# A change to a kernel

A Trainium2 kernel in raw Bass. Each change is traced through the code before it is run; then its result is given, and at the end why.

## The inputs

The reference program's inputs, by name, type and shape:

~~~text
x: float32 [3125, 256]
src: int32 [50000]
dst: int32 [50000]
L0_gnn_W1: float32 [256, 256]
L0_gnn_a1_src: float32 [4, 64]
L0_gnn_a1_dst: float32 [4, 64]
L0_gnn_b1: float32 [256]
L0_gnn_ln_g: float32 [256]
L0_gnn_ln_b: float32 [256]
L0_gnn_W2: float32 [256, 256]
L0_gnn_a2_src: float32 [1, 256]
L0_gnn_a2_dst: float32 [1, 256]
L0_gnn_b2: float32 [256]
L0_mix_ln1_g: float32 [256]
L0_mix_ln1_b: float32 [256]
L0_mix_Wx: float32 [256, 256]
L0_mix_bx: float32 [256]
L0_mix_Wq: float32 [32, 4]
L0_mix_Wk: float32 [32, 4]
L0_mix_Wv: float32 [32, 32]
L0_mix_Wo: float32 [256, 256]
L0_mix_bo: float32 [256]
L0_mix_ln2_g: float32 [256]
L0_mix_ln2_b: float32 [256]
L0_mix_W1: float32 [256, 1024]
L0_mix_b1: float32 [1024]
L0_mix_W2: float32 [1024, 256]
L0_mix_b2: float32 [256]
L0_ffn_Wg: float32 [256, 8]
L0_ffn_bg: float32 [8]
L0_ffn_bias: float32 [8]
L0_ffn_W1: float32 [8, 256, 512]
L0_ffn_b1: float32 [8, 512]
L0_ffn_W2: float32 [8, 512, 256]
L0_ffn_b2: float32 [8, 256]
~~~

## The kernel

This version passes the check below. Parts that the changes do not touch are left out, as marked.

~~~python
from contextlib import ExitStack, contextmanager
import concourse.bass as bass
from concourse import mybir
F32 = mybir.dt.float32
I32 = mybir.dt.int32
U32 = mybir.dt.uint32
ALU = mybir.AluOpType
ACT = mybir.ActivationFunctionType
AX = mybir.AxisListType
P = 128
N, C, E = 3125, 256, 50000
NT = -(-N // P)
NP = NT * P
LAST = N - (NT - 1) * P
LOOPS = 625
CC = C // P
HEADS1, HID = 4, C // 4
MH, DH, KR = 8, 32, 4
FF = 4 * C
FM = FF // P
EX, ED = 8, 512
FE = ED // P
EPS = 1e-5
SLOPE = 0.2
HALF = 4
# ... lines 26 to 32 left out
TR = TT // 4
# ... lines 34 to 41 left out
class Steps:
    def __init__(self, eng, sem):
        self.eng, self.sem, self.n, self.turn = eng, sem, 0, None
    def did(self, ins):
        ins.then_inc(self.sem, 1)
        self.n += 1
    def settle(self):
        self.eng.wait_ge(self.sem, self.n if self.turn is None else self.turn * self.per + self.n)
    def link(self, ins):
        self.did(ins)
        self.settle()
    @contextmanager
    def loop(self, count, per):
        n0 = self.n
        with self.eng.Fori(0, count) as i:
            self.turn, self.per = i, per
# ... lines 58 to 64 stand in the diff
            n = next(phases)
            return lambda name, shape, dt=F32: stack.enter_context(nc.sbuf_tensor(f"{name}_{n}", shape, dt))
        def sems(stack):
            taken = []
            def sem(name):
                taken.append(nc.alloc_semaphore(name=name))
                return taken[-1]
# ... lines 72 to 81 left out
        mixed = nc.dram_tensor("mixed", [NP, C], F32).ap()
# ... lines 83 to 96 left out
        with ExitStack() as layer:
            acc = alloc(layer)("acc1", [P, NT, C + HEADS1])
            wself = alloc(layer)("wself1", [P, NT, HEADS1])
# ... lines 100 to 105 left out
        with ExitStack() as layer:
            acc = alloc(layer)("acc2", [P, NT, C + 1])
            wself = alloc(layer)("wself2", [P, NT, 1])
# ... lines 109 to 114 left out
def node_phase(nc, a, k, alloc, sems, sorted_edges, table1, mixed):
    with ExitStack() as st:
        sb, sem = alloc(st), sems(st)
# ... lines 118 to 127 left out
        tl_i = sb("tl_i", [P, NT], I32)
        cur_slot = sb("cur_slot", [P, 2, HALF], I32)
# ... lines 130 to 137 stand in the diff
        a_row = sb("a_row", [P, 4, C])
        prod = sb("prod", [P, C])
# ... lines 140 to 143 left out
        b1_col = sb("mix_b1_col", [P, FM])
        bo_row, b2_row = sb("bo_row", [1, C]), sb("mix_b2_row", [1, C])
        w1, w2 = sb("mix_w1", [P, CC, FF]), sb("mix_w2", [P, FM, C])
# ... lines 147 to 154 left out
        ek = sb("ek", [P, QK])
        kv, kvr = sb("kv", [QK, C]), sb("kvr", [QK, 1])
# ... lines 157 to 163 stand in the diff
        def pt(name, shape):
# ... lines 165 to 171 stand in the diff
        counted, prefixed, slots_set = sem("counted"), sem("prefixed"), sem("slots_set")
        pool_copied, scattered = sem("pool_copied"), [sem(f"scattered{j}") for j in range(2 * HALF)]
        w_set, var_set, std_set = sem("w_set"), sem("var_set"), sem("std_set")
        hn_set, xcur_set, turned = sem("hn_set"), sem("xcur_set"), sem("turned")
        xnT_set, hnT_set, xmT_set = sem("xnT_set"), sem("hnT_set"), sem("xmT_set")
        h_done, xm_done, qkv_done = sem("h_done"), sem("xm_done"), sem("qkv_done")
        row_set, h_out, v_out, qk_out, tab_out = (sem(n) for n in ("row_set", "h_out", "v_out", "qk_out", "tab_out"))
        q_set, qexp_set, qsoft_set, kmax_set, kexp_set = (sem(n) for n in ("q_set", "qexp_set", "qsoft_set", "kmax_set", "kexp_set"))
        cur_set, qk_turned, qT_set, kv_done = (sem(n) for n in ("cur_set", "qk_turned", "qT_set", "kv_done"))
        kv_set, kv_turned, kvT_set, ko_done, ko_set = (sem(n) for n in ("kv_set", "kv_turned", "kvT_set", "ko_done", "ko_set"))
        qTcur_set, attn_done, fx_set = sem("qTcur_set"), sem("attn_done"), sem("fx_set")
        fn_set, fn_turned, fnT_set = sem("fn_set"), sem("fn_turned"), sem("fnT_set")
        ff_done, g_set, m_done, mix_set, mix_out = (sem(n) for n in ("ff_done", "g_set", "m_done", "mix_set", "mix_out"))
        full = (P - 1) * EC
        loads = 18
        with nc.Block() as block:
            @block.sync
            def _(sp):
# ... lines 190 to 221 left out
                sp.wait_ge(zeroed, 4)
                for h in range(MH):
                    c, r = h * DH // P, h * DH % P
                    for w, name, wide in ((wq, "Wq", KR), (wk, "Wk", KR), (wv, "Wv", DH)):
                        sp.dma_start(w[r:r + DH, c, h * wide:(h + 1) * wide], a["L0_mix_" + name]).then_inc(small_in, 16)
                sp.sem_inc(tab_out, 16)
                with sp.Fori(0, NT) as t:
                    sp.wait_ge(row_set, t + 1)
# ... lines 230 to 236 stand in the diff
            @block.gpsimd
            def _(pool):
# ... lines 239 to 242 left out
                own.did(pool.affine_select(out=ident[:], in_=ones[:], compare_op=ALU.is_equal, fill=0.0, base=0,
# ... lines 244 to 261 left out
                def half(i, y, again):
# ... lines 263 to 265 left out
                    at = i * 2 * HALF + y * HALF
# ... lines 267 to 282 left out
            def _(dve):
                own = Steps(dve, v_own)
                link = own.link
                def copy(dst, src):
                    return dve.tensor_scalar(dst, src, 1.0, None, ALU.mult)
# ... lines 288 to 323 left out
                for layer, w, heads in ((0, gat_w, HEADS1), (1, k["gat2_w"], 1)):
                    for side in range(2):
                        for c in range(CC):
                            link(dve.tensor_tensor(prod[:], w[:, c, 0:C], a_row[:, 2 * layer + side, :], ALU.mult))
                            link(dve.tensor_reduce(w[:, c, C + side * heads:C + (side + 1) * heads],
                                                   prod[:].rearrange("p (h d) -> p h d", h=heads), AX.X, ALU.add))
                dve.sem_inc(w_set, 1)
                def root(n):
                    dve.tensor_scalar(rstd[:], mv[:, :, 1], EPS, None, ALU.add).then_inc(var_set, 1)
                    dve.wait_ge(std_set, n)
                    link(dve.reciprocal(rstd[:], std[:]))
# ... lines 335 to 371 stand in the diff
                link(dve.tensor_reduce(kmax[:], kT[:, 0:N], AX.X, ALU.max))
                dve.tensor_scalar(kmax[:], kmax[:], -1.0, None, ALU.mult).then_inc(kmax_set, 1)
# ... lines 374 to 376 left out
                link(dve.tensor_tensor(q[:], q[:], qm[:].unsqueeze(3).to_broadcast([P, NT, MH, KR]), ALU.mult))
                dve.wait_ge(kexp_set, 1)
                dve.memset(kT[:, N:NP], 0.0).then_inc(qsoft_set, 1)
                with own.loop(NT, 0) as t:
                    dve.wait_ge(qk_turned, t + 2)
                    dve.wait_ge(kv_done, t + 1)
                    copy(qT[:, bass.ds(t * P, P)], ps_a[0:QK, 0:P]).then_inc(qT_set, 1)
# ... lines 384 to 386 left out
                dve.scalar_tensor_tensor(kv[:], ps_c[0:QK, 0:C], kvr[:, 0:1], headmask[:], ALU.mult, ALU.mult).then_inc(kv_set, 1)
                dve.wait_ge(kv_turned, 1)
# ... lines 389 to 410 stand in the diff
                    act.wait_ge(var_set, n + 1)
# ... lines 412 to 423 stand in the diff
                    act.activation(tile_of(h1, t), ps_c[:, 0:C], ACT.Copy).then_inc(h_out, 1)
                    act.activation(tile_of(es1, t), ps_c[:, C:C + HEADS1], ACT.Copy).then_inc(h_out, 1)
                    act.activation(tile_of(ed1, t), ps_c[:, C + HEADS1:C + 2 * HEADS1], ACT.Copy).then_inc(h_out, 1)
# ... lines 427 to 432 stand in the diff
                act.activation(kT[:, 0:N], kT[:, 0:N], ACT.Exp, bias=kmax[:, 0:1]).then_inc(kexp_set, 1)
                act.wait_ge(qsoft_set, 1)
                with act.Fori(0, NT) as t:
                    act.wait_ge(qk_turned, t + 1)
                    act.activation(qcur[:], q[:, bass.ds(t, 1)].rearrange("p o h r -> p (o h r)"), ACT.Copy).then_inc(cur_set, 1)
# ... lines 438 to 453 stand in the diff
                pe.matmul(ps_a[:, 0:NT], ones[:], cnt[:], start=True, stop=True).then_inc(prefixed, 1)
                pe.matmul(ps_b[:, 0:NT], below[:], cnt[:], start=True, stop=True).then_inc(prefixed, 1)
                pe.wait_ge(small_in, 16 * 3 * MH)
                pe.wait_ge(w_set, 1)
# ... lines 458 to 464 stand in the diff
                        pe.transpose(ps_a[:, c * P:(c + 1) * P], xcur[:, c * P:(c + 1) * P], ident[:])
# ... lines 466 to 471 stand in the diff
                        last = pe.matmul(ps_c[:, 0:C + 2 * HEADS1], xnT[:, c, :], gat_w[:, c, :], start=c == 0, stop=c == CC - 1)
                    last.then_inc(h_done, 1)
                    pe.wait_ge(hnT_set, 2 * t + 2)
                    for m in range(CC):
                        for c in range(CC):
# ... lines 477 to 482 stand in the diff
                    for c in range(CC):
                        pe.matmul(ps_e[:, 0:C], xmT[:, c, :], wv[:, c, :], start=c == 0, stop=c == CC - 1)
                    for c in range(CC):
                        pe.matmul(ps_f[:, P:P + QK], xmT[:, c, :], wq[:, c, :], start=c == 0, stop=c == CC - 1)
# ... lines 487 to 492 stand in the diff
                          skip_group_check=True).then_inc(kv_done, 1)
                with pe.Fori(0, NT) as t:
# ... lines 495 to 498 left out
                    pe.matmul(ps_c[0:QK, 0:C + 1], ek[:], tile_of(v1, t), start=False, stop=False,
# ... lines 500 to 507 left out
                for c in range(CC):
                    last = pe.matmul(ps_b[0:QK, 0:C], kvT[:, c, :], wo[:, c, :], start=c == 0, stop=c == CC - 1)
# ... lines 510 to 536 stand in the diff
        rows = sb("rows", [TR, 4, P, 2], I32)
        part = sb("part", [TR, 4, P], I32)
# ... lines 539 to 541 left out
        rows_in, own_s, rows_set, turned = sem("rows_in"), sem("tables_own"), sem("rows_set"), sem("tables_turned")
        rows_out = sem("rows_out")
        with nc.Block() as block:
# ... lines 545 to 553 left out
            def _(dve):
# ... lines 555 to 557 left out
                src, dst = rows[:, :, :, 0], rows[:, :, :, 1]
# ... lines 559 to 584 left out
def segment_max(nc, layer, H, k, es, ed, top_e, em, alloc, sems, src_row):
    with ExitStack() as st:
        sb, sem = alloc(st), sems(st)
# ... lines 588 to 601 left out
        ps_f = [st.enter_context(nc.psum_tensor(f"ps_f{y}_{layer}", [P, 512], F32)) for y in range(2)]
# ... lines 603 to 606 left out
        es_set, dst_set, spread_set, turned, best_set = s("es_set"), s("dst_set"), s("spread_set"), s("spread_turned"), s("best_set")
        picks_free = s("picks_free")
        src_rows = src_row.rearrange("(b n) -> b n", n=BATCH * P)
        with nc.Block() as block:
# ... lines 611 to 621 left out
            def _(dve):
# ... lines 623 to 644 left out
                def fold(b, between):
                    blocks = blocks_of(nc, mybir.EngineType.DVE, k, b)
                    for j in range(BATCH + 1):
# ... lines 648 to 652 left out
                        if j > 0:
                            at = top_e[:, bass.ds(blocks[j - 1], 1), :].rearrange("p o h -> p (o h)")
# ... lines 655 to 734 left out
def weighted_sum(nc, layer, H, k, em, es, acc, wself, table, alloc, sems, dst_row):
    with ExitStack() as st:
        sb, sem = alloc(st), sems(st)
# ... lines 738 to 750 left out
        ps_e = [st.enter_context(nc.psum_tensor(f"ps_e{y}_{layer}", [P, 512], F32)) for y in range(2)]
# ... lines 752 to 757 left out
        logit_set, w_set, msg_set, summed, added = s("logit_set"), s("w_set"), s("msg_set"), s("summed"), s("added")
        dst_rows = dst_row.rearrange("(b n) -> b n", n=BATCH * P)
        with nc.Block() as block:
# ... lines 761 to 786 left out
            def _(dve):
# ... lines 788 to 810 left out
                def add(b, between):
                    blocks = blocks_of(nc, mybir.EngineType.DVE, k, b)
                    for j in range(BATCH):
                        at = acc[:, bass.ds(blocks[j], 1), :].rearrange("p o c -> p (o c)")
# ... lines 815 to 868 left out
            def _(pe):
# ... lines 870 to 883 left out
                def step(i, y4):
# ... lines 885 to 887 left out
                    for j in range(BATCH):
# ... lines 889 to 892 left out
                        pe.wait_ge(added, BATCH * (b + 1) + j + 1)
                        pe.matmul(ps_o[:, j, 0:W], to_dst[:, y4, j, :], rows[:, y4, j, :], start=True, stop=True).then_inc(summed, 1)
                fetch(0, 0)
                with pe.Fori(0, NB // DEPTH) as i:
                    for y in range(DEPTH):
# ... lines 898 to 928 stand in the diff
        ps_t = st.enter_context(nc.psum_tensor("ps_t", [P, 512], F32))
        ps_h = st.enter_context(nc.psum_tensor("ps_h", [P, 512], F32))
        b_in, own_s, var_set, std_set, on_set = (sem(n) for n in ("mid_in", "mid_own", "mid_var", "mid_std", "on_set"))
        turned, rT_set, h_done, row_set, h_out, row_out = (sem(n) for n in ("mid_turned", "rT_set", "mid_h", "row2_set", "h2_out", "row2_out"))
        with nc.Block() as block:
            @block.sync
            def _(sp):
                sp.dma_start(bias_b[:], a["L0_gnn_b1"].partition_broadcast(P)).then_inc(b_in, 16)
# ... lines 937 to 940 left out
                with sp.Fori(0, NT) as t:
                    sp.wait_ge(row_set, t + 1)
                    sp.dma_start(table2[bass.ds(t * P, P), :], tabrow[:]).then_inc(row_out, 16)
                sp.wait_ge(row_out, 16 * (NT + 1))
            @block.vector
            def _(dve):
                own = Steps(dve, own_s)
                link = own.link
                link(dve.tensor_tensor(rden[:], acc[:, :, C:C + HEADS1], wself[:], ALU.add))
# ... lines 950 to 958 stand in the diff
                with own.loop(NT, 0) as t:
                    dve.wait_ge(turned, t + 1)
                    dve.tensor_scalar(hn[:], tile_of(h1, t), mv[:, bass.ds(t, 1), 0:1].rearrange("p o c -> p (o c)"),
                                      rstd[:, bass.ds(t, 1)], ALU.subtract, ALU.mult).then_inc(on_set, 1)
            @block.scalar
            def _(act):
                act.wait_ge(var_set, 1)
                act.activation(std[:], rstd[:], ACT.Sqrt).then_inc(std_set, 1)
# ... lines 967 to 980 left out
            def _(pe):
                pe.sem_inc(turned, 1)
                with pe.Fori(0, NT) as t:
# ... lines 984 to 986 left out
                    last.then_inc(turned, 1)
                    pe.wait_ge(rT_set, 2 * t + 2)
                    pe.wait_ge(h_out, 3 * t + 3)
                    for c in range(CC):
                        last = pe.matmul(ps_h[:, 0:C + 2], rT[:, c, :], gat_w[:, c, :], start=c == 0, stop=c == CC - 1)
                    last.then_inc(h_done, 1)
def experts(nc, a, k, acc, wself, alloc, sems, mixed, out):
# ... lines 994 to 1004 stand in the diff
        gate_rows = sb("gate_rows", [1, 2, EX])
        xT_cur = sb("xT_cur", [P, CC, P])
        lg, lg2 = sb("lg", [P, NT, EX]), sb("lg2", [P, NT, EX])
        eq, first, second, place = (sb(n, [P, NT, EX]) for n in ("eq", "first", "second", "place"))
        v0, v1, w0, w1_ = (sb(n, [P, NT]) for n in ("v0", "v1", "w0", "w1_"))
        c_cur, cT = sb("c_cur", [P, EX]), sb("cT", [EX, P])
        hT = sb("hT", [P, 2, FE, P])
        xT = acc[:].rearrange("p t c -> p (t c)")[:, 0:CC * NP].rearrange("p (c n) -> p c n", c=CC)
        ps_t = st.enter_context(nc.psum_tensor("ps_xt", [P, 512], F32))
# ... lines 1014 to 1025 stand in the diff
            def _(sp):
                sp.dma_start(bias_b[:], a["L0_gnn_b2"].partition_broadcast(P)).then_inc(S["small_in"], 16)
                sp.dma_start(wg[:], a["L0_ffn_Wg"].rearrange("(c p) n -> p c n", p=P)).then_inc(S["small_in"], 16)
                sp.dma_start(gate_rows[:, 0, :], a["L0_ffn_bg"].rearrange("(o n) -> o n", o=1)).then_inc(S["small_in"], 16)
                sp.dma_start(gate_rows[:, 1, :], a["L0_ffn_bias"].rearrange("(o n) -> o n", o=1)).then_inc(S["small_in"], 16)
                sp.dma_start(b2[:], a["L0_ffn_b2"]).then_inc(S["small_in"], 16)
# ... lines 1032 to 1048 stand in the diff
                sp.wait_ge(S["added"], (EX + 1) * NT + 2)
                sp.dma_start(out[(NT - 1) * P:N, :], r[0:LAST, NT - 1, :]).then_inc(S["stored"], 16)
                sp.wait_ge(S["stored"], 16 * NT)
            @block.vector
# ... lines 1053 to 1083 stand in the diff
                number = k["iota_row"][:, 0:EX].unsqueeze(1).to_broadcast([P, NT, EX])
                def largest(src, value, onehot):
                    link(dve.tensor_reduce(value[:], src[:], AX.X, ALU.max))
                    link(dve.tensor_tensor(eq[:], src[:], wide(value), ALU.is_equal))
                    link(dve.tensor_scalar(eq[:], eq[:], -float(EX), float(EX), ALU.mult, ALU.add))
                    link(dve.tensor_tensor(eq[:], eq[:], number, ALU.add))
                    link(dve.tensor_reduce(w0[:], eq[:], AX.X, ALU.min))
                    link(dve.tensor_tensor(onehot[:], number, wide(w0), ALU.is_equal))
# ... lines 1092 to 1103 left out
                dve.sem_inc(S["added"], 2)
                with own.loop(NT, 0) as t:
                    def add_to(pos):
                        dve.wait_ge(S["added"], (EX + 1) * t + pos + 2)
                    at = tile_of(r, t)
                    dve.wait_ge(S["c_turned"], t + 1)
                    dve.tensor_scalar(c_cur[:], tile_of(comb, t), 1.0, None, ALU.mult).then_inc(S["c_set"], 1)
                    for e in range(EX):
                        if e == 3:
                            dve.wait_ge(S["c_turned"], t + 2)
                            dve.tensor_copy(cT[:], ps_c[0:EX, 0:P]).then_inc(S["cT_set"], 1)
                        if e == 5:
                            dve.wait_ge(S["bias_done"], t + 1)
                            add_to(e)
                            dve.tensor_tensor(at, at, ps_t[:, 0:C], ALU.add).then_inc(S["added"], 1)
                        dve.wait_ge(S["w2_done"], EX * t + e + 3)
                        add_to(e + (e >= 5))
                        dve.scalar_tensor_tensor(at, ps_y[e % 2][:, 0:C], comb[:, bass.ds(t, 1), e:e + 1].rearrange("p o c -> p (o c)"),
# ... lines 1122 to 1127 stand in the diff
                with act.Fori(0, NT) as t:
                    act.wait_ge(S["turned"], t + 2)
                    act.activation(xT_cur[:].rearrange("p c n -> p (c n)"), ps_t[:, 0:C], ACT.Copy).then_inc(S["xT_set"], 1)
                    act.activation(xT[:, :, bass.ds(t * P, P)], ps_t[:, 0:C].rearrange("p (c n) -> p c n", c=CC),
                                   ACT.Copy).then_inc(S["xT_all"], 1)
                act.wait_ge(S["gap_set"], 1)
                act.activation(w1_[:], v1[:], ACT.Exp).then_inc(S["gap_exp"], 1)
                act.sem_inc(S["h_set"], 2 * FE)
                act.wait_ge(S["small_in"], 16 * (5 + EX))
                with act.Fori(0, NT) as t:
                    for e in range(EX):
                        act.wait_ge(S["w1_done"], EX * t + e + 1)
                        act.wait_ge(S["w2_done"], EX * t + e + 1)
                        for f in range(FE):
                            act.activation(hT[:, e % 2, f, :], ps_h[e % 2][:, f * P:(f + 1) * P], ACT.Relu,
                                           bias=b1_col[:, e * FE + f:e * FE + f + 1]).then_inc(S["h_set"], 1)
            @block.tensor
            def _(pe):
                pe.wait_ge(S["small_in"], 16 * (5 + EX))
                pe.sem_inc(S["turned"], 1)
                with pe.Fori(0, NT) as t:
                    pe.wait_ge(S["rn_set"], t + 1)
                    pe.wait_ge(S["xT_all"], t + 1)
                    for c in range(CC):
                        last = pe.transpose(ps_t[:, c * P:(c + 1) * P], hn[:, c * P:(c + 1) * P], k["ident"][:])
                    last.then_inc(S["turned"], 1)
                    pe.wait_ge(S["xT_set"], t + 1)
                    for c in range(CC):
                        pe.matmul(ps_c[:, 0:EX], xT_cur[:, c, :], wg[:, c, :], start=c == 0, stop=False)
                    for j in range(2):
                        last = pe.matmul(ps_c[:, 0:EX], k["ones"][0:1, :], gate_rows[:, j, :], start=False, stop=j == 1)
                    last.then_inc(S["lg_done"], 1)
                pe.wait_ge(S["comb_set"], 1)
                pe.wait_ge(S["xT_all"], NT + 1)
# ... lines 1162 to 1182 stand in the diff
                        if e == 3:
# ... lines 1184 to 1193 stand in the diff
def kernel(**inputs):
    import numpy as _np
# ... lines 1196 to 1208 left out
~~~

## The check

Each version is built for the chip and then run in the instruction-level simulator with its race detector on. The run must end, and the outputs must be finite and agree with the reference within bounds. A version can fail by a data race, a semaphore race, a deadlock, NaN or inf, wrong values, a read of memory that it has not written, or a refusal by the build. The simulator fills memory that was never written with NaN and refuses most reads of bytes that still belong to an earlier tile.

## Change 1, to the kernel above

~~~diff
--- before.py
+++ after.py
@@ -58,7 +58,7 @@
             yield i
             assert self.n - n0 == per, (self.n - n0, per)
         self.n, self.turn = n0 + per * count, None
-def build(nc, a, out, dbg=None):
+def build(nc, a, out):
     with ExitStack() as top:
         phases = iter(range(99))
         def alloc(stack):
@@ -130,8 +130,7 @@
         cur_pair = sb("cur_pair", [P, 2, HALF, 2], I32)
         scratch = sb("pool_scratch", [1, 1])
         xn = sb("xn", [P, NT, C])
-        stats, mv = sb("stats", [P, 6]), sb("mv", [P, NT, 2])
-        mv_t, tick = sb("mv_t", [P, 2]), sb("tick", [1, 1])
+        halves, gap, mv = sb("halves", [P, NT, 6]), sb("gap", [P, NT]), sb("mv", [P, NT, 2])
         std, rstd = sb("std", [P, NT]), sb("rstd", [P, NT])
         hn, xcur = sb("hn", [P, C]), sb("xcur", [P, C])
         gat_w = sb("gat1_w", [P, CC, C + 2 * HEADS1])
@@ -157,7 +156,7 @@
         headmask = sb("headmask", [QK, C])
         kvT = sb("kvT", [P, CC, QK])
         ko = sb("ko", [QK, C])
-        gT = sb("gT", [P, FM, P])
+        gT = sb("gT", [P, 2, FM, P])
         mixrow = sb("mixrow", [P, C])
         es1, ed1, h1 = k["es1"], k["ed1"], k["h1"]
         tabrow = sb("tabrow", [P, C + HEADS1])
@@ -165,7 +164,10 @@
             return st.enter_context(nc.psum_tensor(name, shape, F32))
         ps_a, ps_b, ps_c, ps_d = (pt(f"ps_{n}", [P, 512]) for n in "abcd")
         ps_e, ps_f = pt("ps_e", [P, 512]), pt("ps_f", [P, 512])
-        ps_g = pt("ps_g", [P, 2, 512])
+        ps_g, ps_g2 = pt("ps_g", [P, 512]), pt("ps_g2", [P, 512])
+        FB = 512 // P
+        ps_ff = ((ps_g, ps_g2), (ps_e, ps_f))
+        assert FM == 2 * FB and NT % 2 == 1
         edges_pad, consts, fill_set, fill_out = (sem(n) for n in ("edges_pad", "consts", "fill_set", "fill_out"))
         edges_in, x_in, w_in, small_in = (sem(n) for n in ("edges_in", "x_in", "w_in", "small_in"))
         zeroed, v_own = sem("zeroed"), sem("node_dve_own")
@@ -230,7 +232,7 @@
                     sp.dma_start(table1[bass.ds(t * P, P), :], tabrow[:]).then_inc(tab_out, 16)
                 sp.sem_inc(mix_out, 16)
                 with sp.Fori(0, NT) as t:
-                    sp.wait_ge(mix_set, t + 1)
+                    sp.wait_ge(mix_set, t + 2)
                     sp.dma_start(mixed[bass.ds(t * P, P), :], mixrow[:]).then_inc(mix_out, 16)
                 sp.wait_ge(tab_out, 16 * (NT + 1))
                 sp.wait_ge(mix_out, 16 * (NT + 1))
@@ -335,37 +337,46 @@
                 def normed(dst, t):
                     return dve.tensor_scalar(dst, tile_of(xn, t), mv[:, bass.ds(t, 1), 0:1].rearrange("p o c -> p (o c)"),
                                              rstd[:, bass.ds(t, 1)], ALU.subtract, ALU.mult)
-                def moments(t):
-                    own.did(dve.memset(tick[:], 0.0))
-                    link(dve.bn_stats(stats[:], tile_of(xn, t)))
-                    own.did(dve.memset(tick[:], 0.0))
-                    own.did(dve.bn_aggr(mv_t[:], stats[:]))
-                    own.settle()
-                    link(copy(tile_of(mv, t), mv_t[:]))
                 dve.wait_ge(x_in, 32)
                 dve.wait_ge(zeroed, 1)
-                with own.loop(NT, 5) as t:
-                    moments(t)
+                moments(dve, own, xn, halves, gap, mv)
                 root(1)
-                with own.loop(NT, 6) as t:
-                    link(normed(tile_of(xn, t), t))
-                    moments(t)
+                with own.loop(NT, 1) as t:
+                    own.did(normed(tile_of(xn, t), t))
+                own.settle()
+                moments(dve, own, xn, halves, gap, mv)
                 root(2)
                 dve.sem_inc(qk_out, 2)
-                with own.loop(NT, 0) as t:
+                def hn_of(t):
                     dve.wait_ge(turned, t + 1)
                     normed(hn[:], t).then_inc(hn_set, 1)
+                def hnT_of(t):
                     dve.wait_ge(turned, t + 2)
                     for c in range(CC):
                         dve.tensor_scalar(hnT[:, c, :], ps_b[:, c * P:(c + 1) * P], bias_cols[:, 0, c:c + 1],
                                           bias_cols[:, 1, c:c + 1], ALU.mult, ALU.add).then_inc(hnT_set, 1)
+                def xmT_of(t):
                     dve.wait_ge(xm_done, t + 1)
                     for c in range(CC):
                         dve.tensor_scalar(xmT[:, c, :], ps_d[:, c * P:(c + 1) * P], bias_cols[:, 2, c:c + 1],
                                           None, ALU.add).then_inc(xmT_set, 1)
+                def qk_of(t):
                     dve.wait_ge(qkv_done, t + 1)
                     copy(q[:, bass.ds(t, 1)].rearrange("p o h r -> p (o h r)"), ps_f[:, P:P + QK]).then_inc(qk_out, 1)
                     copy(kT[:, bass.ds(t * P, P)], ps_f[0:QK, 0:P]).then_inc(qk_out, 1)
+                hn_of(0)
+                hnT_of(0)
+                hn_of(1)
+                with dve.Fori(0, NT - 2) as t:
+                    xmT_of(t)
+                    hnT_of(t + 1)
+                    hn_of(t + 2)
+                    qk_of(t)
+                xmT_of(NT - 2)
+                hnT_of(NT - 1)
+                qk_of(NT - 2)
+                xmT_of(NT - 1)
+                qk_of(NT - 1)
                 dve.wait_ge(qk_out, 2 * NT + 2)
                 link(dve.tensor_reduce(qm[:], q[:], AX.X, ALU.max))
                 dve.tensor_tensor(q[:], q[:], qm[:].unsqueeze(3).to_broadcast([P, NT, MH, KR]), ALU.subtract).then_inc(q_set, 1)
@@ -389,22 +400,35 @@
                 dve.tensor_copy(kvT[:].rearrange("p c q -> p (c q)"), ps_a[:, 0:CC * QK]).then_inc(kvT_set, 1)
                 dve.wait_ge(ko_done, 1)
                 dve.tensor_copy(ko[:], ps_b[0:QK, 0:C]).then_inc(ko_set, 1)
-                with own.loop(NT, 5) as t:
-                    dve.wait_ge(attn_done, t + 1)
+                with dve.Fori(0, NT) as t:
+                    dve.wait_ge(attn_done, t + 2)
                     dve.tensor_tensor(tile_of(xn, t), ps_d[:, 0:C], tile_of(xn, t), ALU.add).then_inc(fx_set, 1)
-                    dve.wait_ge(fx_set, t + 2)
-                    moments(t)
+                dve.wait_ge(fx_set, NT + 1)
+                moments(dve, own, xn, halves, gap, mv)
                 root(3)
-                with own.loop(NT, 0) as t:
+                def fn_of(t):
                     dve.wait_ge(fn_turned, t + 1)
                     normed(hn[:], t).then_inc(fn_set, 1)
+                def fnT_of(t):
                     dve.wait_ge(fn_turned, t + 2)
                     for c in range(CC):
                         dve.tensor_scalar(hnT[:, c, :], ps_a[:, c * P:(c + 1) * P], bias_cols[:, 3, c:c + 1],
                                           bias_cols[:, 4, c:c + 1], ALU.mult, ALU.add).then_inc(fnT_set, 1)
-                    dve.wait_ge(m_done, t + 1)
+                def mix_of(t):
+                    dve.wait_ge(m_done, t + 3)
                     dve.wait_ge(mix_out, 16 * (t + 1))
                     dve.tensor_tensor(mixrow[:], ps_d[:, 0:C], tile_of(xn, t), ALU.add).then_inc(mix_set, 1)
+                fn_of(0)
+                for t in range(2):
+                    fnT_of(t)
+                    fn_of(t + 1)
+                with dve.Fori(0, NT - 3) as t:
+                    fnT_of(t + 2)
+                    fn_of(t + 3)
+                    mix_of(t)
+                fnT_of(NT - 1)
+                for t in range(NT - 3, NT):
+                    mix_of(t)
             @block.scalar
             def _(act):
                 for n in range(2):
@@ -412,12 +436,13 @@
                     act.activation(std[:], rstd[:], ACT.Sqrt).then_inc(std_set, 1)
                 act.sem_inc(h_out, 3)
                 act.sem_inc(v_out, 1)
-                with act.Fori(0, NT) as t:
+                def xcur_of(t):
                     act.wait_ge(hn_set, t + 1)
                     act.wait_ge(turned, t + 1)
                     act.activation(xcur[:], tile_of(xn, t), ACT.Copy).then_inc(xcur_set, 1)
-                    act.wait_ge(turned, t + 2)
+                def xnT_of():
                     act.activation(xnT[:].rearrange("p c n -> p (c n)"), ps_a[:, 0:C], ACT.Copy).then_inc(xnT_set, 1)
+                def outputs(t):
                     act.wait_ge(h_done, t + 1)
                     act.wait_ge(tab_out, 16 * (t + 1))
                     act.activation(tabrow[:], ps_c[:, 0:C + HEADS1], ACT.Copy).then_inc(row_set, 1)
@@ -427,6 +452,19 @@
                     act.wait_ge(qkv_done, t + 1)
                     act.activation(v1[:, bass.ds(t, 1), 0:C].rearrange("p o c -> p (o c)"), ps_e[:, 0:C],
                                    ACT.Copy).then_inc(v_out, 1)
+                xcur_of(0)
+                act.wait_ge(turned, 2)
+                xnT_of()
+                xcur_of(1)
+                with act.Fori(0, NT - 2) as t:
+                    act.wait_ge(turned, t + 3)
+                    xnT_of()
+                    xcur_of(t + 2)
+                    outputs(t)
+                act.wait_ge(turned, NT + 1)
+                xnT_of()
+                outputs(NT - 2)
+                outputs(NT - 1)
                 act.wait_ge(q_set, 1)
                 act.activation(q[:], q[:], ACT.Exp).then_inc(qexp_set, 1)
                 act.wait_ge(kmax_set, 1)
@@ -438,16 +476,21 @@
                     act.activation(kcur[:], kT[:, bass.ds(t * P, P)], ACT.Copy).then_inc(cur_set, 1)
                 act.wait_ge(qT_set, 2 * NT)
                 with act.Fori(0, NT) as t:
-                    act.wait_ge(fx_set, t + 1)
+                    act.wait_ge(attn_done, t + 1)
                     act.activation(qTcur[:], qT[:, bass.ds(t * P, P)], ACT.Copy).then_inc(qTcur_set, 1)
                 act.wait_ge(var_set, 3)
                 act.activation(std[:], rstd[:], ACT.Sqrt).then_inc(std_set, 1)
                 act.preload_act_table(ACT.Gelu)
-                with act.Fori(0, NT) as t:
+                def gelu(t, y):
                     act.wait_ge(ff_done, t + 1)
+                    act.wait_ge(m_done, t + 1)
                     for f in range(FM):
-                        act.activation(gT[:, f, :], ps_g[:].rearrange("p b n -> p (b n)")[:, f * P:(f + 1) * P], ACT.Gelu,
+                        act.activation(gT[:, y, f, :], ps_ff[y][f // FB][:, f % FB * P:(f % FB + 1) * P], ACT.Gelu,
                                        bias=b1_col[:, f:f + 1]).then_inc(g_set, 1)
+                with act.Fori(0, NT // 2) as i:
+                    for y in range(2):
+                        gelu(i * 2 + y, y)
+                gelu(NT - 1, 0)
             @block.tensor
             def _(pe):
                 pe.wait_ge(counted, 1)
@@ -458,7 +501,7 @@
                 pe.wait_ge(w_in, 16 * loads)
                 pe.wait_ge(slots_set, 1)
                 pe.sem_inc(turned, 1)
-                with pe.Fori(0, NT) as t:
+                def turn(t):
                     pe.wait_ge(hn_set, t + 1)
                     pe.wait_ge(xcur_set, t + 1)
                     for c in range(CC):
@@ -466,6 +509,7 @@
                     for c in range(CC):
                         last = pe.transpose(ps_b[:, c * P:(c + 1) * P], hn[:, c * P:(c + 1) * P], ident[:])
                     last.then_inc(turned, 1)
+                def h_and_xm(t):
                     pe.wait_ge(xnT_set, t + 1)
                     pe.wait_ge(h_out, 3 * t + 3)
                     for c in range(CC):
@@ -477,6 +521,7 @@
                             last = pe.matmul(ps_d[:, m * P:(m + 1) * P], wx[:, c, m * P:(m + 1) * P], hnT[:, c, :],
                                              start=c == 0, stop=c == CC - 1)
                     last.then_inc(xm_done, 1)
+                def qkv(t):
                     pe.wait_ge(xmT_set, 2 * t + 2)
                     pe.wait_ge(v_out, t + 1)
                     pe.wait_ge(qk_out, 2 * t + 2)
@@ -487,6 +532,13 @@
                     for c in range(CC):
                         last = pe.matmul(ps_f[0:QK, 0:P], wk[:, c, :], xmT[:, c, :], start=c == 0, stop=c == CC - 1)
                     last.then_inc(qkv_done, 1)
+                turn(0)
+                with pe.Fori(0, NT - 1) as t:
+                    h_and_xm(t)
+                    turn(t + 1)
+                    qkv(t)
+                h_and_xm(NT - 1)
+                qkv(NT - 1)
                 pe.sem_inc(qk_turned, 1)
                 pe.wait_ge(h_out, 3 * NT + 3)
                 pe.matmul(ps_c[0:QK, 0:C + 1], zrow[:, 0:QK], zrow[:], start=True, stop=False,
@@ -510,27 +562,53 @@
                 last.then_inc(ko_done, 1)
                 pe.wait_ge(ko_set, 1)
                 pe.sem_inc(fx_set, 1)
+                pe.sem_inc(attn_done, 1)
                 with pe.Fori(0, NT) as t:
                     pe.wait_ge(qTcur_set, t + 1)
+                    pe.wait_ge(fx_set, t + 1)
                     pe.matmul(ps_d[:, 0:C], qTcur[:], ko[:], start=True, stop=False)
                     pe.matmul(ps_d[:, 0:C], ones[0:1, :], bo_row[:], start=False, stop=True).then_inc(attn_done, 1)
-                pe.sem_inc(fn_turned, 1)
-                with pe.Fori(0, NT) as t:
+                pe.wait_ge(fx_set, NT + 1)
+                def turn_fn(t):
                     pe.wait_ge(fn_set, t + 1)
+                    pe.wait_ge(fnT_set, 2 * t + 2)
                     for c in range(CC):
                         last = pe.transpose(ps_a[:, c * P:(c + 1) * P], hn[:, c * P:(c + 1) * P], ident[:])
                     last.then_inc(fn_turned, 1)
-                    pe.wait_ge(fnT_set, 2 * t + 2)
+                def up(t, y):
+                    pe.wait_ge(fnT_set, 2 * t + 4)
+                    pe.wait_ge(g_set, FM * (t + 1))
                     for f in range(FM):
                         for c in range(CC):
-                            last = pe.matmul(ps_g[:].rearrange("p b n -> p (b n)")[:, f * P:(f + 1) * P],
+                            last = pe.matmul(ps_ff[y][f // FB][:, f % FB * P:(f % FB + 1) * P],
                                              w1[:, c, f * P:(f + 1) * P], hnT[:, c, :], start=c == 0, stop=c == CC - 1)
                     last.then_inc(ff_done, 1)
-                    pe.wait_ge(g_set, FM * (t + 1))
+                def down(t, y):
+                    pe.wait_ge(g_set, FM * (t + 3))
+                    pe.wait_ge(mix_set, t + 1)
                     pe.matmul(ps_d[:, 0:C], ones[0:1, :], b2_row[:], start=True, stop=False)
                     for f in range(FM):
-                        last = pe.matmul(ps_d[:, 0:C], gT[:, f, :], w2[:, f, :], start=False, stop=f == FM - 1)
+                        last = pe.matmul(ps_d[:, 0:C], gT[:, y, f, :], w2[:, f, :], start=False, stop=f == FM - 1)
                     last.then_inc(m_done, 1)
+                pe.sem_inc(fn_turned, 1)
+                pe.sem_inc(fnT_set, 2)
+                pe.sem_inc(g_set, 2 * FM)
+                pe.sem_inc(mix_set, 1)
+                pe.sem_inc(m_done, 2)
+                turn_fn(0)
+                up(0, 0)
+                turn_fn(1)
+                with pe.Fori(0, (NT - 3) // 2) as i:
+                    for y in range(2):
+                        up(i * 2 + y + 1, 1 - y)
+                        turn_fn(i * 2 + y + 2)
+                        down(i * 2 + y, y)
+                up(NT - 2, 1)
+                turn_fn(NT - 1)
+                down(NT - 3, 0)
+                up(NT - 1, 0)
+                down(NT - 2, 1)
+                down(NT - 1, 0)
 def edge_tables(nc, k, alloc, sems, sorted_edges, dst_row, src_row):
     with ExitStack() as st:
         sb, sem = alloc(st), sems(st)
@@ -898,31 +976,36 @@
                         step(i, y)
 def tile_of(t3, t):
     return t3[:, bass.ds(t, 1), :].rearrange("p o c -> p (o c)")
-def aggregate(dve, own, H, h1, acc, wself, bias_b, part, t):
+def aggregate(dve, own, H, h1, acc, wself, bias_b):
     link = own.link
-    heads = [P, H, C // H]
     def by_head(ap):
-        return ap.rearrange("p (h d) -> p h d", h=H)
-    wide = lambda w: tile_of(w, t).unsqueeze(2).to_broadcast(heads)
-    link(dve.tensor_tensor(by_head(part[:]), by_head(tile_of(h1, t)), wide(wself[0]), ALU.mult))
-    link(dve.tensor_tensor(part[:], part[:], acc[:, bass.ds(t, 1), 0:C].rearrange("p o c -> p (o c)"), ALU.add))
-    link(dve.tensor_tensor(by_head(part[:]), by_head(part[:]), wide(wself[1]), ALU.mult))
-    link(dve.tensor_tensor(tile_of(h1, t), part[:], bias_b[:], ALU.add))
-def moments(dve, own, src, t, tick, stats, mv_t, mv):
-    own.did(dve.memset(tick[:], 0.0))
-    own.link(dve.bn_stats(stats[:], tile_of(src, t)))
-    own.did(dve.memset(tick[:], 0.0))
-    own.did(dve.bn_aggr(mv_t[:], stats[:]))
+        return ap.rearrange("p t (h d) -> p t h d", h=H)
+    def wide(w):
+        return w[:].unsqueeze(3).to_broadcast([P, NT, H, C // H])
+    link(dve.tensor_tensor(by_head(h1[:]), by_head(h1[:]), wide(wself[0]), ALU.mult))
+    link(dve.tensor_tensor(h1[:], h1[:], acc[:, :, 0:C], ALU.add))
+    link(dve.tensor_tensor(by_head(h1[:]), by_head(h1[:]), wide(wself[1]), ALU.mult))
+    link(dve.tensor_tensor(h1[:], h1[:], bias_b[:].unsqueeze(1).to_broadcast([P, NT, C]), ALU.add))
+def moments(dve, own, src, halves, gap, mv):
+    with own.loop(NT, 1) as t:
+        own.did(dve.bn_stats(tile_of(halves, t), tile_of(src, t)))
     own.settle()
-    own.link(dve.tensor_scalar(tile_of(mv, t), mv_t[:], 1.0, None, ALU.mult))
+    mean, var = mv[:, :, 0], mv[:, :, 1]
+    own.did(dve.tensor_tensor(gap[:], halves[:, :, 1], halves[:, :, 4], ALU.subtract))
+    own.did(dve.tensor_tensor(mean, halves[:, :, 1], halves[:, :, 4], ALU.add))
+    own.link(dve.tensor_tensor(var, halves[:, :, 2], halves[:, :, 5], ALU.add))
+    own.did(dve.tensor_scalar(mean, mean, 0.5, None, ALU.mult))
+    own.did(dve.tensor_scalar(var, var, 1.0 / C, None, ALU.mult))
+    own.link(dve.tensor_tensor(gap[:], gap[:], gap[:], ALU.mult))
+    own.link(dve.scalar_tensor_tensor(var, gap[:], 0.25, var, ALU.mult, ALU.add))
 def between_layers(nc, a, k, acc, wself, alloc, sems, table2):
     with ExitStack() as st:
         sb, sem = alloc(st), sems(st)
         h1, gat_w = k["h1"], k["gat2_w"]
-        bias_b, part, hn = sb("gnn_b1_b", [P, C]), sb("part", [P, C]), sb("on", [P, C])
+        bias_b, hn = sb("gnn_b1_b", [P, C]), sb("on", [P, C])
         g_col, b_col = sb("g_col", [P, CC]), sb("b_col", [P, CC])
         rden = sb("rden", [P, NT, HEADS1])
-        stats, mv, mv_t, tick = sb("stats_o", [P, 6]), sb("mv_o", [P, NT, 2]), sb("mv_ot", [P, 2]), sb("tick_o", [1, 1])
+        halves, gap, mv = sb("halves_o", [P, NT, 6]), sb("gap_o", [P, NT]), sb("mv_o", [P, NT, 2])
         std, rstd = sb("std_o", [P, NT]), sb("rstd_o", [P, NT])
         rT = sb("rT", [P, CC, P])
         tabrow = sb("tabrow2", [P, C + 1])
@@ -950,9 +1033,8 @@
                 link(dve.tensor_scalar(rden[:], rden[:], 1e-30, None, ALU.max))
                 link(dve.reciprocal(rden[:], rden[:]))
                 dve.wait_ge(b_in, 48)
-                with own.loop(NT, 9) as t:
-                    aggregate(dve, own, HEADS1, h1, acc, (wself, rden), bias_b, part, t)
-                    moments(dve, own, h1, t, tick, stats, mv_t, mv)
+                aggregate(dve, own, HEADS1, h1, acc, (wself, rden), bias_b)
+                moments(dve, own, h1, halves, gap, mv)
                 dve.tensor_scalar(rstd[:], mv[:, :, 1], EPS, None, ALU.add).then_inc(var_set, 1)
                 dve.wait_ge(std_set, 1)
                 link(dve.reciprocal(rstd[:], std[:]))
@@ -994,11 +1076,13 @@
     with ExitStack() as st:
         sb, sem = alloc(st), sems(st)
         r = k["h1"]
-        bias_b, part, hn = sb("gnn_b2_b", [P, C]), sb("part_r", [P, C]), sb("rn", [P, C])
+        bias_b, hn = sb("gnn_b2_b", [P, C]), sb("rn", [P, C])
         rden = sb("rden_r", [P, NT, 1])
-        stats, mv, mv_t, tick = sb("stats_r", [P, 6]), sb("mv_r", [P, NT, 2]), sb("mv_rt", [P, 2]), sb("tick_r", [1, 1])
+        halves, gap, mv = sb("halves_r", [P, NT, 6]), sb("gap_r", [P, NT]), sb("mv_r", [P, NT, 2])
         std, rstd = sb("std_r", [P, NT]), sb("rstd_r", [P, NT])
-        add = sb("add", [P, 2, 5, C])
+        GROUP = 5
+        assert NT % GROUP == 0 and NT // GROUP % 2 == 1
+        add = sb("add", [P, 2, 2, GROUP, C])
         w1, w2 = sb("ffn_w1", [P, EX * CC, ED]), sb("ffn_w2", [P, EX * FE, C])
         b1_col, b2 = sb("ffn_b1_col", [P, EX * FE]), sb("ffn_b2", [EX, C])
         wg = sb("wg", [P, CC, EX])
@@ -1014,12 +1098,11 @@
         ps_c = st.enter_context(nc.psum_tensor("ps_cb", [P, 512], F32))
         ps_h = [st.enter_context(nc.psum_tensor(f"ps_eh{y}", [P, 512], F32)) for y in range(2)]
         ps_y = [st.enter_context(nc.psum_tensor(f"ps_ey{y}", [P, 512], F32)) for y in range(2)]
-        names = ("small_in", "w_in", "add_in", "own", "var", "std", "rn_set", "turned", "xT_set", "lg_done", "lg_set",
+        names = ("small_in", "w_in", "own", "var", "std", "rn_set", "turned", "xT_set", "lg_done", "lg_set",
                  "gap_set", "gap_exp", "comb_set", "c_set", "c_turned", "cT_set", "bias_done", "w1_done", "h_set",
-                 "w2_done", "added", "stored", "used", "xT_all", "zeroed")
+                 "w2_done", "added", "stored", "used", "xT_all")
         S = {n: sem("ffn_" + n) for n in names}
-        GROUP = 5
-        assert NT % GROUP == 0
+        add_in = [sem(f"ffn_add_in{y}") for y in range(2)]
         comb = lg2
         with nc.Block() as block:
             @block.sync
@@ -1032,17 +1115,14 @@
                 with nc.allow_non_contiguous_dma(reason="biases, one a partition"):
                     for e in range(EX):
                         sp.dma_start(b1_col[:, e * FE:(e + 1) * FE], a["L0_ffn_b1"][e].rearrange("(f p) -> p f", p=P)).then_inc(S["small_in"], 16)
-                sp.wait_ge(S["zeroed"], 1)
                 for gr in range(NT // GROUP):
-                    if gr > 0:
-                        sp.wait_ge(S["used"], gr)
-                    lo, n = gr * GROUP, GROUP if gr < NT // GROUP - 1 else GROUP - 1
-                    sp.dma_start(add[:, 0, 0:n, :], a["x"][lo * P:(lo + n) * P, :].rearrange("(t p) c -> p t c", p=P)).then_inc(S["add_in"], 16)
-                    sp.dma_start(add[:, 1, :, :], mixed[lo * P:(lo + GROUP) * P, :].rearrange("(t p) c -> p t c", p=P)).then_inc(S["add_in"], 16)
+                    if gr > 1:
+                        sp.wait_ge(S["used"], gr - 1)
+                    lo, n, y = gr * GROUP, GROUP if gr < NT // GROUP - 1 else GROUP - 1, gr % 2
+                    sp.dma_start(add[:, y, 0, 0:n, :], a["x"][lo * P:(lo + n) * P, :].rearrange("(t p) c -> p t c", p=P)).then_inc(add_in[y], 16)
+                    sp.dma_start(add[:, y, 1, :, :], mixed[lo * P:(lo + GROUP) * P, :].rearrange("(t p) c -> p t c", p=P)).then_inc(add_in[y], 16)
                     if n < GROUP:
-                        sp.dma_start(add[0:LAST, 0, n, :], a["x"][(NT - 1) * P:N, :]).then_inc(S["add_in"], 16)
-                sp.dma_start(w1[:], a["L0_ffn_W1"].rearrange("e (c p) n -> p (e c) n", p=P)).then_inc(S["w_in"], 16)
-                sp.dma_start(w2[:], a["L0_ffn_W2"].rearrange("e (f p) n -> p (e f) n", p=P)).then_inc(S["w_in"], 16)
+                        sp.dma_start(add[0:LAST, y, 0, n, :], a["x"][(NT - 1) * P:N, :]).then_inc(add_in[y], 16)
                 with sp.Fori(0, NT - 1) as t:
                     sp.wait_ge(S["added"], (EX + 1) * (t + 1) + 2)
                     sp.dma_start(out[bass.ds(t * P, P), :], tile_of(r, t)).then_inc(S["stored"], 16)
@@ -1053,31 +1133,38 @@
             def _(dve):
                 own = Steps(dve, S["own"])
                 link = own.link
-                link(dve.memset(add[:, 0, GROUP - 1, :], 0.0))
-                dve.sem_inc(S["zeroed"], 1)
                 link(dve.tensor_tensor(rden[:], acc[:, :, C:C + 1], wself[:], ALU.add))
                 link(dve.tensor_scalar(rden[:], rden[:], 1e-30, None, ALU.max))
                 link(dve.reciprocal(rden[:], rden[:]))
                 dve.wait_ge(S["small_in"], 16 * (5 + EX))
-                with own.loop(NT, 4) as t:
-                    aggregate(dve, own, 1, r, acc, (wself, rden), bias_b, part, t)
+                aggregate(dve, own, 1, r, acc, (wself, rden), bias_b)
                 for gr in range(NT // GROUP):
-                    dve.wait_ge(S["add_in"], 32 * (gr + 1) + (16 if gr == NT // GROUP - 1 else 0))
+                    last = gr == NT // GROUP - 1
+                    dve.wait_ge(add_in[gr % 2], 32 * (gr // 2 + 1) + (16 if last else 0))
                     at = r[:, gr * GROUP:(gr + 1) * GROUP, :]
-                    link(dve.tensor_tensor(at, at, add[:, 0], ALU.add))
-                    link(dve.tensor_tensor(at, at, add[:, 1], ALU.add))
+                    n = GROUP - 1 if last else GROUP
+                    own.did(dve.tensor_tensor(at[:, 0:n], at[:, 0:n], add[:, gr % 2, 0, 0:n], ALU.add))
+                    if last:
+                        own.did(dve.tensor_tensor(at[0:LAST, n], at[0:LAST, n], add[0:LAST, gr % 2, 0, n], ALU.add))
+                    own.settle()
+                    link(dve.tensor_tensor(at, at, add[:, gr % 2, 1], ALU.add))
                     dve.sem_inc(S["used"], 1)
-                with own.loop(NT, 5) as t:
-                    moments(dve, own, r, t, tick, stats, mv_t, mv)
+                moments(dve, own, r, halves, gap, mv)
                 dve.tensor_scalar(rstd[:], mv[:, :, 1], EPS, None, ALU.add).then_inc(S["var"], 1)
                 dve.wait_ge(S["std"], 1)
                 link(dve.reciprocal(rstd[:], std[:]))
-                with own.loop(NT, 0) as t:
+                def normed(t):
                     dve.wait_ge(S["turned"], t + 1)
                     dve.tensor_scalar(hn[:], tile_of(r, t), mv[:, bass.ds(t, 1), 0:1].rearrange("p o c -> p (o c)"),
                                       rstd[:, bass.ds(t, 1)], ALU.subtract, ALU.mult).then_inc(S["rn_set"], 1)
+                def logits(t):
                     dve.wait_ge(S["lg_done"], t + 1)
                     dve.tensor_scalar(tile_of(lg, t), ps_c[:, 0:EX], 1.0, None, ALU.mult).then_inc(S["lg_set"], 1)
+                normed(0)
+                with dve.Fori(0, NT - 1) as t:
+                    normed(t + 1)
+                    logits(t)
+                logits(NT - 1)
                 dve.wait_ge(S["lg_set"], NT)
                 def wide(v):
                     return v[:].unsqueeze(2).to_broadcast([P, NT, EX])
@@ -1122,6 +1209,8 @@
                                                  at, ALU.mult, ALU.add).then_inc(S["added"], 1)
             @block.scalar
             def _(act):
+                act.dma_start(w1[:], a["L0_ffn_W1"].rearrange("e (c p) n -> p (e c) n", p=P)).then_inc(S["w_in"], 16)
+                act.dma_start(w2[:], a["L0_ffn_W2"].rearrange("e (f p) n -> p (e f) n", p=P)).then_inc(S["w_in"], 16)
                 act.wait_ge(S["var"], 1)
                 act.activation(std[:], rstd[:], ACT.Sqrt).then_inc(S["std"], 1)
                 act.sem_inc(S["xT_all"], 1)
@@ -1162,21 +1251,19 @@
                 pe.wait_ge(S["w_in"], 32)
                 pe.sem_inc(S["c_turned"], 1)
                 pe.sem_inc(S["w2_done"], 2)
-                with pe.Fori(0, NT) as t:
-                    def up(e):
-                        pe.wait_ge(S["h_set"], FE * (EX * t + e) + FE)
-                        for f in range(FE):
-                            for c in range(CC):
-                                last = pe.matmul(ps_h[e % 2][:, f * P:(f + 1) * P], w1[:, e * CC + c, f * P:(f + 1) * P],
-                                                 xT[:, c, bass.ds(t * P, P)], start=c == 0, stop=c == CC - 1)
-                        last.then_inc(S["w1_done"], 1)
-                    def read_by(e):
-                        e2 = e - 2
-                        return (EX + 1) * t + (e2 + (e2 >= 5) + 3 if e2 >= 0 else e2 + 3)
-                    up(0)
+                def up(t, e):
+                    pe.wait_ge(S["h_set"], FE * (EX * t + e) + FE)
+                    for f in range(FE):
+                        for c in range(CC):
+                            last = pe.matmul(ps_h[e % 2][:, f * P:(f + 1) * P], w1[:, e * CC + c, f * P:(f + 1) * P],
+                                             xT[:, c, bass.ds(t * P, P)], start=c == 0, stop=c == CC - 1)
+                    last.then_inc(S["w1_done"], 1)
+                def tile(t, ends):
                     for e in range(EX):
                         if e + 1 < EX:
-                            up(e + 1)
+                            up(t, e + 1)
+                        elif not ends:
+                            up(t + 1, 0)
                         if e == 1:
                             pe.wait_ge(S["c_set"], t + 1)
                             pe.transpose(ps_c[0:EX, 0:P], c_cur[:], k["ident"][:]).then_inc(S["c_turned"], 1)
@@ -1184,10 +1271,15 @@
                             pe.wait_ge(S["cT_set"], t + 1)
                             pe.matmul(ps_t[:, 0:C], cT[:], b2[:], start=True, stop=True).then_inc(S["bias_done"], 1)
                         pe.wait_ge(S["h_set"], FE * (EX * t + e) + 3 * FE)
-                        pe.wait_ge(S["added"], read_by(e))
+                        before = e - 2
+                        pe.wait_ge(S["added"], (EX + 1) * t + before + (before >= 5) + 3)
                         for f in range(FE):
                             last = pe.matmul(ps_y[e % 2][:, 0:C], hT[:, e % 2, f, :], w2[:, e * FE + f, :], start=f == 0, stop=f == FE - 1)
                         last.then_inc(S["w2_done"], 1)
+                up(0, 0)
+                with pe.Fori(0, NT - 1) as t:
+                    tile(t, False)
+                tile(NT - 1, True)
 _INS = ["x", "src", "dst"] + ["L0_gnn_" + n for n in ("W1", "a1_src", "a1_dst", "b1", "ln_g", "ln_b", "W2", "a2_src", "a2_dst", "b2")] \
     + ["L0_mix_" + n for n in ("ln1_g", "ln1_b", "Wx", "bx", "Wq", "Wk", "Wv", "Wo", "bo", "ln2_g", "ln2_b", "W1", "b1", "W2", "b2")] \
     + ["L0_ffn_" + n for n in ("Wg", "bg", "bias", "W1", "b1", "W2", "b2")]
~~~

### Trace

1. The hunks, in diff order (NT = 25, C = 256, FM = 8, EX = 8, FE = 4, LAST = 53).
 - `build` loses an argument.
 - Node buffers: `stats`, `mv_t`, `tick` go; `halves` [P,25,6] and `gap` [P,25] come; `gT` doubles to 8 KiB a partition.
 - PSUM: `ps_g` (2 banks) becomes `ps_g`, `ps_g2`; `ps_ff` also reuses `ps_e`, `ps_f`.
 - SP waits `mix_set` at t + 2.
 - Node DVE, ACT and PE loops are skewed: `hn`, `hnT`, `xmT`, `xcur`, `xnT`, then attention, then the FFN with new sem_incs.
 - `aggregate` and `moments` work on whole tensors, with their buffers in `between_layers` and `experts`.
 - `experts`: `add` is double-buffered with `add_in[y]`, `zeroed` goes, and w1/w2 loads move to the ACT queue.
 - `experts` DVE: `normed` and `logits` are skewed over `hn`, `ps_c`, `rn_set`, `lg_done`.
 - `experts` PE: `up` crosses the tile edge.

2. PSUM and indices. `ps_a` to `ps_f`, `ps_g` and `ps_g2` are eight one-bank tensors, as 6 + 2 were before. FM = 2 × 4 and 25 is odd, so the assert holds. The SBUF totals cannot be formed from the printed lines.

3. New `moments`. Are the statistics ordered? Twenty-five `bn_stats` go to separate tiles of `halves`, with one `did` per trip matching per = 1, then `own.settle()`. `gap`, the mean sum and the var sum follow, settled by a `link`; the scalings and the square are settled before `scalar_tensor_tensor`. Combining means at slots 1, 4 and sums at 2, 5 as (sum)/C + gap²/4 is right if a half is count, mean, count × variance. The Trainium skill does not say this layout. The second call rewrites `halves` and `mv` after the settled `normed` loop. Ordering closes; the layout is a small residual risk.

4. First node pipeline, `hnT` and `xmT`. Can DVE overwrite `hnT` while PE reads it? `hnT_of(t + 1)` follows `xmT_of(t)`, which waits `xm_done` t + 1, after the matmuls on `hnT`. `xmT_of(t + 1)` follows `qk_of(t)`, which waits `qkv_done` t + 1. PE rewrites `ps_d` only after `qkv(t)` waited `xmT_set` 2t + 2. DVE covers `hn` 0, 1, 2..24; `hnT` 0, 1..23, 24; `qk` 0..22, 23, 24. Closed.

5. Same pipeline, ACT. `xnT_of()` for tile t + 1 waits `turned` t + 3, the end of `turn(t + 1)`; PE issued `h_and_xm(t)` before it. Does that prove the older matmuls read `xnT`? The TensorE page of the Trainium skill states that matmuls start and complete in program order, and that a transpose is a matmul, so it does. `ps_a` is rewritten after `xnT_set` t + 1, and `ps_c` after `h_out` 3t + 3.
 Does it hang? Middle trip t = 10: ACT waits `turned` 13 from `turn(11)`, which follows `h_and_xm(10)`; that needs `h_out` 33 from `outputs(9)`, the trip before. `turn(11)` needs `hn_of(11)` and `xcur_of(11)`, both from trip 9. `outputs(10)` needs `qkv(10)`, after `xmT_of(10)`. No cycle.

6. Attention. PE presets `attn_done` 1 and `fx_set` 1. ACT writes `qTcur` for t after `attn_done` t + 1, the end of t - 1; PE rewrites `ps_d` after `fx_set` t + 1; DVE reads at `attn_done` t + 2. `dve.wait_ge(fx_set, NT + 1)` precedes `moments`. Closed.

7. FFN presets: `fnT_set` 2, `g_set` 16, `mix_set` 1, `m_done` 2. `up(2)` waits `g_set` 24, which is gelu(0), the last reader of its banks. `down(0)` waits 24, also gelu(0). gelu(2) waits `m_done` 3, `down(0)`, the last reader of `gT[0]`. `fnT_of(t)` waits `turn_fn(t)`, issued after `up(t - 1)`, so `hnT` is free. `mix_of(0)` waits `m_done` 3 and raises `mix_set` to 2, which SP awaits. PE's loop of 11 reaches up 22, turn 23, down 21; the tail does the rest with parities 1, 0, 0, 1, 0, and gelu ends at tile 24 with y = 0. DVE's 22 trips plus tail cover mix 0..24. Counts agree.

8. `aggregate`: each of its four in-place operations is a `link`; operands are [P,25,H,C/H] with three free dimensions, like the kept `qm` multiply on [P,NT,MH,KR]. Closed.

9. `add`. Groups 0, 2, 4 use y = 0 and wait 32, 64, 112 = 96 + 16; groups 1, 3 wait 32, 64. Group 2's load waits `used` 1. Is the never-zeroed tail of group 4 read? DVE reads `add[0:LAST, gr % 2, 0, n]`, exactly the 53 partitions loaded. w1 and w2 go through ACT, an HWDGE queue, and PE waits `w_in` 32. Closed.

10. `normed`/`logits` skew. `hn` first: `normed(t + 1)` waits `turned` t + 2, after PE's transposes of tile t, so `hn` is free. Next `ps_c`, one buffer. PE writes it with `pe.matmul(ps_c[:, 0:EX], xT_cur[:, c, :], wg[:, c, :], start=c == 0, stop=False)` and raises `lg_done`; DVE reads it in `logits(t)`. What keeps PE's tile t + 1 from writing before that read ends?
 PE's waits for tile 1 are `rn_set` 2, `xT_all` 2, `xT_set` 2. `rn_set` 2 comes from `normed(1)`. Before, `normed(1)` followed `logits(0)` in DVE's stream; now the first trip is `normed(1)` then `logits(0)`, so `rn_set` 2 says nothing of `logits(0)`. `xT_all` 2 (preset 1) and `xT_set` 2 come from ACT, which waits only `turned` and reads `ps_t`. `lg_set` is awaited only by DVE, at NT, after the loop.

11. Tile 1 by hand. DVE issues `normed(1)` at `turned` 2, which PE raises before tile 0's gate matmuls. `rn_set` can therefore reach 2 while PE is still on tile 0. PE then finishes tile 0 (`lg_done` 1), transposes tile 1, waits for ACT's copy and writes `ps_c` again. DVE wakes on `lg_done` 1 and reads `ps_c` meanwhile. The read is often first, but no semaphore makes it so. The middle trip t = 12 is the same: PE needs `rn_set` 14 from `normed(13)`, issued before `logits(12)`. The last pair is `logits(23)` against tile 24, where `normed(24)` again precedes `logits(23)`. All 24 pairs lie open. The PSUM page warns that a TensorE write and a VectorE read in one bank and quadrant at once collide, with no arbitration.

12. Remaining place: `up(t + 1, 0)` at e = 7 waits `h_set` 32(t + 1) + 4; with preset 8 that is the ReLU of expert 6 of tile t, the last reader of `ps_h[0]`. For e = 0 the `added` wait is 9t + 1, the value the old `read_by` gave. No fault.

13. Weighing: the node pipelines and expert tail close on their waits, and the `bn_stats` layout is a lesser doubt. The missing edge from `logits(t)` to PE's next write of `ps_c` exists in every schedule as an unordered pair, whether or not timing makes them meet. A race detector that looks for ordering should report write against read on `ps_c`. The forecast is a data race in `experts`.

Verdict before the run: it fails with a data race (chance of passing: 6 in 100).

### Result

The version failed with a data race.

~~~text
PsumBankConflict: PSUM bank conflict (core 0): PE WRITE(ps_cb) and the earlier DVE READ(ps_cb) both use PSUM bank 1, partitions 0-31, and nothing orders them: the earlier instruction is DVE instruction #7104 and engine PE is only synchronized with DVE instructions through #7103.
Prior Instruction I-5055 : DVE TensorScalarPtr out=[dt.float32@lg_16_set:R[DVE_tmp_5053][[200, 128], [1, 8]]] in=[dt.float32@ps_cb_set:[[512, 128], [1, 8]], 1] op0=AluOpType.mult reverse0=False op1=AluOpType.bypass reverse1=False apply_transpose=False is_tensor_scalar_addr=False is_scalar_tensor_tensor=False is_tensor_tensor_scan=False negate_second_output=False  update:S[ffn_lg_set]++1
Current Instruction I-5343 :  PE Matmult wait:S[ffn_xT_set]>=R[PE_tmp_5336] out=[dt.float32@ps_cb_set:[[512, 128], [1, 8]]] in=[dt.float32@wg_16_set:[[16, 128], [1, 8]], dt.float32@xT_cur_16_set:[[256, 128], [1, 128]]] start_tensor_calc=True stop_tensor_calc=False tile_size=(128, 128) tile_position=(0, 0) 
~~~

## Trying a fix

Steps 10 and 11 found this fault. I-5055 is the `logits` read of `ps_cb`, DVE #7104; I-5343 is PE's gate matmul, synchronized only through #7103, the `normed` ahead of it. PE has to wait on `lg_set` before that matmul.

~~~diff
--- before.py
+++ after.py
@@ -1166,5 +1166,5 @@
                     logits(t)
                 logits(NT - 1)
-                dve.wait_ge(S["lg_set"], NT)
+                dve.wait_ge(S["lg_set"], NT + 1)
                 def wide(v):
                     return v[:].unsqueeze(2).to_broadcast([P, NT, EX])
@@ -1235,4 +1235,5 @@
                 pe.wait_ge(S["small_in"], 16 * (5 + EX))
                 pe.sem_inc(S["turned"], 1)
+                pe.sem_inc(S["lg_set"], 1)
                 with pe.Fori(0, NT) as t:
                     pe.wait_ge(S["rn_set"], t + 1)
@@ -1242,4 +1243,5 @@
                     last.then_inc(S["turned"], 1)
                     pe.wait_ge(S["xT_set"], t + 1)
+                    pe.wait_ge(S["lg_set"], t + 1)
                     for c in range(CC):
                         pe.matmul(ps_c[:, 0:EX], xT_cur[:, c, :], wg[:, c, :], start=c == 0, stop=False)
~~~

With a preset of 1, `lg_set` t + 1 proves `logits(t - 1)` finished before PE rewrites `ps_c`. That read needs only `lg_done` t and `normed(t)`, both supplied earlier, so no cycle forms. DVE's final wait counts 25 reads plus the preset. What remains is anything the first fault hid: the expert tail, whose counts agree on paper, and the values from the new `moments`. A pass is likely. Chance of passing: 88 in 100.

The patched version passed the check.

The run confirms the wait on `lg_set` and the matching counts of the preset and `NT + 1`; the patched version was not run on a chip. The patch cures the fault. It gives up only the overlap of `logits(t - 1)` with the gate matmuls of tile t, which was the race itself; `normed(t + 1)` still stands ahead of `logits(t)`. The three hunks were tested together, none alone.

## Why change 1 failed

The rule is in the code's waits: a write into the one buffer `ps_c` needs a wait that comes after the last read of it. Before the change `logits(t)` preceded `normed(t + 1)`, so `rn_set` covered the read.

The Trainium skill's PSUM page says that a TensorE write and a VectorE read in one bank and quadrant at once are not arbitrated, raise an error and mostly give the reader wrong data, so a run on a chip could give wrong outputs when they meet (not run).

The trace in hindsight. The forecast was right. Steps 10 and 11 decided it, and they hold: PE's waits for tile 1 were listed and none covers `logits(0)`. The recount gives 24 open pairs, `logits(0)` to `logits(23)`. "The read is often first" in step 11 is a guess about timing, though the message does have the read earlier. Step 3's doubt about the `bn_stats` layout is settled for the simulator, since the patched version keeps that `moments` and its outputs pass the check. Step 8 gives all four operations of `aggregate` operands of [P,25,H,C/H]; only the two multiplies have them, and the two adds work on [P,NT,C], with two free dimensions, which harms nothing. The same pass bears out the orderings that the other steps closed, in the simulator.

To carry over. When a software-pipelining change moves a producer ahead of a read of a reused buffer on the same engine, in PSUM or SBUF, list the waits of that buffer's next writer and check that one still comes after that read; a semaphore raised by the moved producer no longer does.
